# A change to a kernel

A Trainium2 kernel in raw Bass. Each change is traced through the code before it is run; then its result is given, and at the end why.

## The inputs

The reference program's inputs, by name, type and shape:

~~~text
x: float32 [4, 512, 512]
ctx_2048: float32 [4, 512, 512]
mask_BxS2_bk0: bool [4, 512]
L0_attn_q_w: float32 [512, 512]
L0_attn_q_b: float32 [512]
L0_attn_kv_w: float32 [1024, 512]
L0_attn_kv_b: float32 [1024]
L0_attn_o_w: float32 [512, 512]
L0_xattn_gamma: float32 []
L0_ffn_w_gate: float32 [2048, 512]
L0_ffn_w_up: float32 [2048, 512]
L0_ffn_w_down: float32 [512, 2048]
L1_attn_Wqkv: float32 [512, 1536]
L1_attn_bqkv: float32 [1536]
L1_attn_Wo: float32 [512, 512]
L1_attn_bo: float32 [512]
L1_ffn_gate_up_packed: int32 [2816, 64]
L1_ffn_gate_up_scales: float16 [4, 2816]
L1_ffn_down_packed: int32 [512, 176]
L1_ffn_down_scales: float16 [11, 512]
~~~

## The kernel

This version passes the check below. Parts that the changes do not touch are left out, as marked.

~~~python
from contextlib import ExitStack
import concourse.bass as bass
import numpy as np
from concourse import mybir
F32 = mybir.dt.float32
F32R = mybir.dt.float32r
BF16 = mybir.dt.bfloat16
F16 = mybir.dt.float16
I32 = mybir.dt.int32
U32 = mybir.dt.uint32
U8 = mybir.dt.uint8
U16 = mybir.dt.uint16
# ... lines 13 to 15 left out
P = 128
B, S, D = 4, 512, 512
NT = S // P
NF = D // P
LOWEST = -3.0e38
LN_EPS = 1e-5
ROUND = 1.5 * 2.0 ** 23
# ... lines 23 to 25 left out
        self.nc, self.tiles, self.names, self.stage, self.sems = nc, tiles, names, stage, []
    def sbuf(self, name, shape, dt=F32, side="left"):
        return self.tiles.enter_context(self.nc.sbuf_tensor(f"{self.stage}_{name}", shape, dt, side=side))
    def sem(self, name):
        self.sems.append(self.names.enter_context(self.nc.semaphore(f"{self.stage}_{name}")))
        return self.sems[-1]
# ... lines 32 to 38 left out
        for sem in self.sems:
# ... lines 40 to 47 left out
def transpose_tiles(pe, bank, source, ident, tiles=4):
    for k in range(tiles):
        last = pe.transpose(bank[:, k * P:(k + 1) * P], source[:, k, :], ident)
    return last
def split_matmuls(pe, bank, lhs, rhs, tiles, before=None):
# ... lines 53 to 56 left out
        last = pe.matmul(bank, lhs(a, k), rhs(c, k), start=n == 0, stop=n == len(steps) - 1)
# ... lines 58 to 60 left out
    for sem, value in waits:
# ... lines 62 to 64 left out
def wait_tile(eng, sem, b, t, per=1, k=None):
# ... lines 66 to 77 left out
        self.X, self.stats, self.mean_var = X, tiles.stats, tiles.mean_var
# ... lines 79 to 91 left out
    def scale(self, dve, b, tiles=range(NT)):
# ... lines 93 to 101 left out
        self.X, self.stats, self.mean_var = X, tiles.stats, tiles.mean_var
# ... lines 103 to 138 left out
        act.activation(self.tile(b, t), self.tile(b, t), ACT.Identity, bias=self.var[:, i:i + 1],
                       scale=self.rstd[:, i:i + 1]).then_inc(self.normed, 1)
# ... lines 141 to 149 left out
def rope_attention(nc, block, names, pairs, x_in, xT_in, qk_wT, v_w, o_wT, qk_bias, qk_bias_turned, v_bias, cos, sin, X, norm_tiles, banks, ident):
    NQ = 2 * NF
    with ExitStack() as ctx:
        m = Memory(nc, ctx, names, "rope")
        wT = m.sbuf("wT", [P, 2, NF, 2, D], F32R)
        xt = m.sbuf("xt", [P, NF, S])
        fold = m.sbuf("fold", [P, 2, NF, D], F32R)
        bias = m.sbuf("bias", [P, NQ])
        bias_turned = m.sbuf("bias_turned", [P, NQ])
        v_column = m.sbuf("v_column", [P, NF])
# ... lines 160 to 169 left out
        neg = m.sbuf("neg", [P, NT])
        total = m.sbuf("total", [P, NT])
        inverse = m.sbuf("inverse", [P, NT])
# ... lines 173 to 188 left out
        consts, v_loaded, o_loaded = (m.sem(n) for n in ("consts", "v_loaded", "o_loaded"))
# ... lines 190 to 198 left out
        v_ready, v_biased, v_high, v_low = (m.sem(n) for n in ("v_ready", "v_biased", "v_high", "v_low"))
        scores_ready, neg_ready, probs_ready, p_turned, p_high, p_low = (
            m.sem(n) for n in ("scores_ready", "neg_ready", "probs_ready", "p_turned", "p_high", "p_low"))
        out_ready, inverted = m.sem("out_ready"), m.sem("inverted")
# ... lines 203 to 244 left out
        def _(pool):
            def add(b, o):
# ... lines 247 to 468 left out
class TernaryWeights:
# ... lines 470 to 476 left out
        self.first = m.sbuf("first", [P, self.CHUNK], BF16, side="right")
        self.sums = m.sbuf("sums", [P, 3, 8], side="right")
# ... lines 479 to 483 left out
        self.ones_set, self.summed, self.totals, self.spread, self.measured, self.rated, self.clipped, self.kept = (
            m.sem(n) for n in ("ones_set", "summed", "totals", "spread", "measured", "rated", "clipped", "kept"))
# ... lines 486 to 492 left out
        columns = rows(sources[w])[:, :, c * D:(c + 1) * D] if w < 2 else rows(sources[w])[:, 4 * c:4 * c + 4]
# ... lines 494 to 501 left out
    def total(self, dve, of, n):
# ... lines 503 to 517 left out
    def shift_by_act(self, act, n):
        act.wait_ge(self.rated, n // 8 + 1)
        act.activation(self.chunks[n], self.chunks[n], ACT.Copy, scale=self.rate[:, n // 4:n // 4 + 1],
                       bias=ROUND).then_inc(self.shifted_by_act, 1)
# ... lines 522 to 535 left out
class HeadPairs:
# ... lines 537 to 539 left out
        self.ctx_in, self.X = ctx_in, X
# ... lines 541 to 568 left out
    def lows(self, pool, g):
# ... lines 570 to 576 left out
def head_attention(nc, block, names, past, pairs, start, ctxT_in, gamma_in, w_ternary, weights, X, norm_tiles, banks, ident):
    DH, NH = 64, 2
# ... lines 579 to 582 left out
    BY_ACT = (1, 3, 4, 6, 7)
# ... lines 584 to 589 left out
    with ExitStack() as ctx:
# ... lines 591 to 596 left out
        neg = m.sbuf("neg", [P, 2, TILES])
        total = m.sbuf("total", [P, 2, TILES])
        inverse = m.sbuf("inverse", [P, 2, TILES])
        spread = m.sbuf("spread", [P, 2, D])
# ... lines 601 to 607 left out
        scores_ready, neg_ready, probs_ready, p_turned, kept_by_act, kept_by_dve = (
            m.sem(n) for n in ("scores_ready", "neg_ready", "probs_ready", "p_turned", "kept_by_act", "kept_by_dve"))
        inverted, o_ready, spread_ready, spread_kept, scaled = (
            m.sem(n) for n in ("inverted", "o_ready", "spread_ready", "spread_kept", "scaled"))
# ... lines 612 to 646 left out
        def _(pool):
# ... lines 648 to 650 left out
            def add(g):
# ... lines 652 to 752 left out
        def _(pe):
            for n in range(ALL + TILES):
# ... lines 755 to 765 left out
                if g == MEANS and k == 3:
# ... lines 767 to 769 left out
                    pe.matmul(banks[7][:, 0:2], weights.ones[:], weights.sums2[:, 0:2], start=True,
                              stop=True).then_inc(weights.spread, 1)
                t = n - LAG
                if 0 <= t < ALL:
# ... lines 774 to 778 left out
                    transpose_tiles(pe, banks[3 + t % 2], probs[:, t % 4].rearrange("p (l q) -> p l q", l=NF),
                                    ident).then_inc(p_turned, 1)
                if g >= 1 and k in (4, 6):
# ... lines 782 to 794 left out
                    if f0 == 2:
                        last.then_inc(o_ready, 1)
                        pe.wait_ge(gamma_ready, 1)
                        pe.wait_ge(inverted, j + 1)
                        if j >= 1:
                            pe.wait_ge(spread_kept, j)
                        if g == MEANS:
                            pe.wait_ge(weights.measured, 1)
                        for qq in range(NF):
                            for hh in range(NH):
                                at = slice(DH * hh, DH * hh + DH)
                                one = inverse[:, j % 2, hh * NF + qq:hh * NF + qq + 1].to_broadcast([P, DH])
                                last = pe.matmul(banks[7][at, qq * P:(qq + 1) * P], one, gamma_eye[:], start=True, stop=True)
                        last.then_inc(spread_ready, 1)
            start.turn_q(pe, 0)
        return Past(norm, names, m.sems)
class TernaryStart:
# ... lines 812 to 818 left out
        self.weights, self.hadamard, self.X, self.banks, self.ident = weights, hadamard, X, banks, ident
# ... lines 820 to 835 left out
    def quantized(self, dve, t):
        i = slice(t % NT, t % NT + 1)
        x = self.X[:, t // NT, t % NT, :]
        if t == 0:
            dve.tensor_copy(self.eye16[:], self.ident).then_inc(self.eye_ready, 1)
# ... lines 841 to 844 left out
        dve.reciprocal(self.rate[:, i], self.step_x[:, i]).then_inc(self.rated, 1)
        dve.tensor_scalar(self.steps[:, t % NT], self.weights.mean[:, 0:2], self.step_x[:, i], None, ALU.mult)
        dve.wait_ge(self.rated, t + 1)
        dve.tensor_scalar(self.q32[:], x, self.rate[:, i], ROUND, ALU.mult, ALU.add).then_inc(self.q_shifted, 1)
# ... lines 849 to 853 left out
    def turn_q(self, pe, t, bank=None):
# ... lines 855 to 860 left out
    def keep_q(self, act, t, bank=None):
        act.wait_ge(self.q_turned, t + 1)
        source = (self.banks[5][:] if bank is None else bank).bitcast(BF16)
        act.activation(self.qT[:, t % 2].rearrange("p f n -> p (f n)"), source[:, 0:D], ACT.Copy).then_inc(self.qT_ready, 1)
class CausalStart:
    DH, GH = 32, 4
# ... lines 867 to 871 left out
    def __init__(self, nc, names, begin, top, gpsimd_copies, wqkv, qk_bias, X, banks, ident):
        m = self.m = Memory(nc, None, names, "causal_start")
        self.nc, self.begin, self.end, self.top, self.bottom = nc, begin, begin, top, top
        self.wqkv, self.qk_bias, self.X, self.banks, self.ident = wqkv, qk_bias, X, banks, ident
        GH = self.GH
        self.wH, self.wL = self.right("wH", [P, NF, 3 * D]), self.right("wL", [P, NF, 3 * D])
        self.raw = nc.alloc_sbuf_tensor_at("causal_raw", [P, NF, 3 * D], F32, offset=self.bottom)
        self.xT = self.right("xT", [P, 2, NF, S])
        self.qk = self.left("qk", [P, 2, 2, S], F32R)
# ... lines 881 to 890 stand in the diff
        self.bias_loaded, self.warmed, self.masks, self.scaled_bias = (
            m.sem(n) for n in ("bias_loaded", "warmed", "masks", "scaled_bias"))
# ... lines 893 to 895 left out
    def left(self, name, shape, dt=F32):
        size = -(-int(np.prod(shape[1:])) * 4 // 32) * 32
        self.end += size
        return self.nc.alloc_sbuf_tensor_at(f"causal_{name}", shape, dt, offset=self.end - size)
# ... lines 900 to 911 left out
    def load_bias(self, sp):
        sp.dma_start(self.bias[:], self.qk_bias).then_inc(self.bias_loaded, 16)
# ... lines 914 to 933 left out
    def warm(self, act):
        act.wait_ge(self.bias_loaded, 16)
        act.activation(self.extra[:, 0:1], self.bias[:, 0:1], ACT.Exp).then_inc(self.warmed, 1)
    def scale_bias(self, dve):
        dve.wait_ge(self.warmed, 1)
        dve.tensor_scalar(self.bias[:, 0:NF], self.bias[:, 0:NF], self.SCALE, None, ALU.mult).then_inc(self.scaled_bias, 1)
    def turn_x(self, pe, f):
        transpose_tiles(pe, self.banks[f], self.X[:, 0][:, :, f * P:(f + 1) * P], self.ident).then_inc(self.x_turned, 1)
    def x_highs(self, act, f):
        act.wait_ge(self.x_turned, f + 1)
        act.activation(self.xT[:, 0, f], self.banks[f][:], ACT.Copy).then_inc(self.x_high, 1)
# ... lines 945 to 950 left out
        w, at = (self.wH, self.wL), slice(j * D, j * D + P)
# ... lines 952 to 954 left out
    def high(self, act, G, j, bank):
# ... lines 956 to 958 left out
        if G:
            for copies in self.stacked[j]:
                act.wait_ge(copies, 16 * 3 * self.GH // 2 * G)
        act.activation(self.qk[:, j, 0], bank[:], ACT.Identity, bias=self.column(G, j)).then_inc(self.qk_high, 1)
    def low(self, dve, G, j, bank):
        dve.wait_ge(self.qk_high, 2 * G + j + 1)
        dve.scalar_tensor_tensor(out=self.qk[:, j, 1], in0=bank[:], scalar=self.column(G, j),
                                 in1=self.qk[:, j, 0].bitcast(F32), op0=ALU.add, op1=ALU.subtract).then_inc(self.qk_low, 1)
    def stack(self, eng, G, j, by):
        DH, to = self.DH, (self.qS, self.kS)[j]
        eng.wait_ge(self.qk_low, 2 * G + j + 1)
        for c, part in enumerate(self.PARTS[j]):
            for h in (2 * by, 2 * by + 1):
                eng.dma_start(to[DH * c:DH * c + DH, G % 2, h].bitcast(F32),
                              self.qk[DH * h:DH * h + DH, j, part].bitcast(F32)).then_inc(self.stacked[j][by], 16)
    def masked_above(self, pool):
        ones = self.qk[:, 1, 1].bitcast(F32)[:, 0:P]
        pool.memset(self.lowest[:], self.MASKED).then_inc(self.masks, 1)
# ... lines 977 to 981 left out
        pool.tensor_copy(self.mask[:], ones).then_inc(self.masks, 1)
def ternary_ffn(nc, block, names, past, start, then, w_ternary, weights, X, norm_tiles, banks, ident):
# ... lines 984 to 990 left out
    with ExitStack() as ctx:
# ... lines 992 to 1328 left out
        def _(pe):
# ... lines 1330 to 1392 left out
            def step(t):
                gate_up(t, 0)
                if t == 2:
                    pe.wait_ge(weights.totals, 2)
                    pe.matmul(banks[4][:, 0:1], weights.ones[:], weights.sums2[:, 2:3], start=True,
                              stop=True).then_inc(weights.spread, 1)
# ... lines 1399 to 1428 left out
            then.project(pe, 1)
            down(LAST - 1)
# ... lines 1431 to 1437 stand in the diff
    MASKED = first.MASKED
    TILE = (3, 3, 3, 3, 2, 2, 2, 2, 1, 1, 0)
    FIRST = (0, 1, 2, 3, 0, 1, 2, 3, 0, 2, 0)
    HEADS = (1, 1, 1, 1, 1, 1, 1, 1, 2, 2, 4)
    UNITS = ((3, 0), (3, 1), (3, 2), (3, 3), (2, 0), (2, 1), (2, 2), (1, 0), (1, 1), (0, 0))
    NU = len(UNITS) + 1
    ROW = (0, 4, 7, 9)
    TURN = (5, 6, 7, 8, 9, 10, 11, 12, 13, 14, 15)
    BY_ACT = (1, 3, 4, 5, 7, 8, 9)
# ... lines 1447 to 1451 left out
    SUMS = 3
    TURN_X = ((5, 7), (6, 6), (8, 6), (9, 7))
    COPIES = 16 * 3 * GH // 2
    LATER = (NT - 1) * GH
    with ExitStack() as ctx:
# ... lines 1457 to 1472 stand in the diff
        flat = pT[:].rearrange("p r h t -> p (r h t)")
        bo = spread[:]
        at_tile = (None, 7 * GH * P, 4 * GH * P, 0)
        def probs_of(i):
            if i == 0:
                return probs_of(2)[:, :, 0:P]
            return probs[:, at_tile[i]:at_tile[i] + (i + 1) * GH * P].rearrange("p (h s) -> p h s", h=GH)
# ... lines 1480 to 1496 stand in the diff
            b, at = divmod(n - OUT, NF * STEPS)
            t, half = divmod(at, STEPS)
# ... lines 1499 to 1506 left out
        def unit_kept(n):
            G, u = divmod(n, NU)
            first = sum(one in BY_ACT for one in range(u))
            if u in BY_ACT:
                return kept_by_act, G * len(BY_ACT) + first + 1
            return kept_by_dve, G * (NU - len(BY_ACT)) + u - first + 1
# ... lines 1513 to 1518 left out
        def stack(eng, G, j, by):
# ... lines 1520 to 1522 left out
            first.stack(eng, G, j, by)
        @block.sync
        def _(sp):
            stack(sp, 0, 0, 0)
            stack(sp, 0, 1, 0)
# ... lines 1528 to 1534 stand in the diff
                stack(sp, G, 1, 0)
                if G == NF + 5:
                    past.clear(sp, norm.var_ready)
            sp.wait_ge(qk_ready, 2 * GROUPS)
            start.load(sp)
        @block.gpsimd
        def _(pool):
            past.over(pool)
# ... lines 1543 to 1549 stand in the diff
            first.kv_lows(pool, 9)
            stack(pool, 1, 1, 1)
            first.kv_lows(pool, 11)
            for G in range(1, GROUPS + 1):
                b, g = divmod(G, NF)
                if G % NF in (2, 0):
# ... lines 1556 to 1561 left out
                    for t in (0, 1) if G % NF else (2, 3):
                        pool.tensor_tensor(X[:, past_b, t, :], X[:, past_b, t, :], o_bias[:], ALU.add).then_inc(biased, 1)
# ... lines 1564 to 1570 left out
        def _(act):
            past.over(act)
            def x_highs(b, f, bank):
                act.wait_ge(x_turned, b * NF + f + 1)
                act.activation(xT[:, 0, f], banks[bank][:], ACT.Copy).then_inc(x_high, 1)
            def keep(G, u):
                act.wait_ge(p_turned, G * NU + u + 1)
                act.wait_ge(values_done, G)
                i, j = UNITS[u]
                act.activation(pT[:, ROW[j] + i - j].rearrange("p h t -> p (h t)"), banks[3 + (G * NU + u) % 2][:],
                               ACT.Copy).then_inc(kept_by_act, 1)
            def keep_v(b, t):
                act.wait_ge(v_ready, b * NT + t + 1)
                act.wait_ge(values_done, b * NF)
                act.activation(v[:, t], banks[6 + t % 2][:], ACT.Copy).then_inc(v_kept, 1)
            def exps(n):
# ... lines 1587 to 1589 left out
                if i == 0:
                    act.wait_ge(p_turned, G * NU + 5)
                elif G:
                    act.wait_ge(p_turned, (G - 1) * NU + (None, 9, 10, 4)[i])
                for one in range(heads):
                    at = columns.start + one
                    act.activation(probs_of(i)[:, h + one], view[:, one], ACT.Exp, bias=neg[:, G % 2, at:at + 1],
# ... lines 1597 to 1605 stand in the diff
                act.activation(spread[:], banks[7][:], ACT.Copy).then_inc(spread_kept, 1)
            for n in range(GROUPS * STEPS + 10):
                G, k = divmod(n, STEPS)
                b, g = divmod(G, NF)
                for u in BY_ACT:
                    if (k - TURN[u] - 1) % STEPS == 0 and 0 <= (n - TURN[u] - 1) // STEPS < GROUPS:
                        keep((n - TURN[u] - 1) // STEPS, u)
                if G + 1 < GROUPS and k - late(G + 1) in (PROJECT[0][-1] + 1, PROJECT[1][-1] + 1):
                    first.high(act, G + 1, (PROJECT[0][-1] + 1, PROJECT[1][-1] + 1).index(k - late(G + 1)), bank_of(G + 1, (PROJECT[0][-1] + 1, PROJECT[1][-1] + 1).index(k - late(G + 1))))
# ... lines 1615 to 1626 stand in the diff
                if G >= 1 and k == 0:
                    own_weights(G - 1)
        @block.vector
        def _(dve):
# ... lines 1631 to 1635 left out
            def keep(G, u):
                dve.wait_ge(p_turned, G * NU + u + 1)
                dve.wait_ge(values_done, G)
                i, j = UNITS[u]
                dve.tensor_copy(pT[:, ROW[j] + i - j].rearrange("p h t -> p (h t)"),
                                banks[3 + (G * NU + u) % 2][:]).then_inc(kept_by_dve, 1)
            def cover(n):
# ... lines 1643 to 1645 left out
                if heads == 1:
                    dve.copy_predicated(own_tile[:, 0], mask[:], lowest[:, 0:1].to_broadcast([P, P])).then_inc(masked, 1)
                else:
                    dve.copy_predicated(own_tile, mask[:].unsqueeze(1).to_broadcast([P, heads, P]),
                                        lowest[:, 0:1].unsqueeze(1).to_broadcast([P, heads, P])).then_inc(masked, 1)
            def tops(n):
# ... lines 1652 to 1654 left out
                if i == NT - 1:
                    dve.tensor_reduce(neg[:, G % 2, columns], view, AX, ALU.max, negate=True).then_inc(neg_ready, 1)
                else:
                    dve.tensor_reduce(neg[:, G % 2, columns], view, AX, ALU.max, negate=True).then_inc(tops_ready, 1)
                if n + 1 < GROUPS * STEPS:
                    cover(n + 1)
                if i < NT - 1:
                    dve.wait_ge(tops_ready, G * (STEPS - GH) + k - GH + 1)
                    dve.tensor_scalar(neg[:, G % 2, columns], neg[:, G % 2, columns], -MASKED, None,
                                      ALU.min).then_inc(neg_ready, 1)
            def invert(G):
# ... lines 1666 to 1672 stand in the diff
                old = total[:, G % 2]
# ... lines 1674 to 1689 stand in the diff
                if G >= SLOTS:
                    dve.wait_ge(out_ready, ((G - SLOTS) // NF + 1) * NT)
                dve.tensor_tensor(oT[:, G % SLOTS], banks[5][:], spread[:], ALU.mult).then_inc(o_scaled, 1)
# ... lines 1693 to 1699 stand in the diff
                dve.tensor_tensor(X[:, b, t, :], banks[5][:], X[:, b, t, :], ALU.add).then_inc(norm.summed, 1)
            cover(0)
            for n in range(GROUPS * STEPS + 11):
# ... lines 1703 to 1721 left out
                    past.norm.scale(dve, 0, B * NT - 4 + n)
                if n == 7:
# ... lines 1724 to 1735 stand in the diff
                    invert(G - 1)
                if half == 2:
# ... lines 1738 to 1744 left out
            for t in range(NT):
                dve.wait_ge(out_ready, (B - 1) * NT + t + 1)
                dve.tensor_tensor(X[:, B - 1, t, :], banks[6 + t % 2][:], X[:, B - 1, t, :], ALU.add).then_inc(norm.summed, 1)
        @block.tensor
        def _(pe):
            w = (wH, wL)
            def turn_x(b, f, bank):
# ... lines 1752 to 1754 left out
                if bank == 7:
                    pe.wait_ge(spread_kept, b * NF - (3 if f == 0 else 2))
                elif f > 1:
                    pe.wait_ge(x_low, b * NF + f)
                transpose_tiles(pe, banks[bank], X[:, b][:, :, f * P:(f + 1) * P], ident).then_inc(x_turned, 1)
            def project(G, j, n):
                at = slice(j * D + G % NF * P, j * D + (G % NF + 1) * P)
                a, c = PASSES[n]
                if n == 0:
                    if G < NF:
                        first.wait_split(pe, j, G)
                    pe.wait_ge(x_high, (G // NF + 1) * NF)
                    pe.wait_ge(x_low, G // NF * NF + 3)
                    if bank_of(G, j) is banks[7]:
                        pe.wait_ge(spread_kept, max(G - 2, 0))
# ... lines 1770 to 1773 left out
                    if G % NF == 2 and j == 0:
                        pe.wait_ge(v_kept, G // NF * NT + 3)
# ... lines 1776 to 1781 left out
            def project_v(b, t):
                if b == 0:
                    first.wait_split(pe, 2, NF - 1)
                if t % 2:
                    pe.wait_ge(spread_kept, b * NF)
                else:
                    pe.wait_ge(qk_low, 2 * (b * NF + 2))
                if t >= 2:
                    pe.wait_ge(v_kept, b * NT + t - 1)
                split_matmuls(pe, banks[6 + t % 2][:], lambda a, k: xT[:, a, k, t * P:(t + 1) * P],
                              lambda a, k: w[a][:, k, 2 * D:3 * D], NF).then_inc(v_ready, 1)
            def sum_values(b):
                pe.wait_ge(v_kept, (b + 1) * NT)
                if b == 0:
                    pe.wait_ge(bias_kept, 1)
                pe.wait_ge(o_scaled, b * NF)
# ... lines 1798 to 1804 stand in the diff
                view, i, h, heads, _ = tile(n)
                if k == 0:
                    for copies in q_stacked + k_stacked:
                        pe.wait_ge(copies, COPIES * (G + 1))
                if n >= 3:
                    pe.wait_ge(probs_ready, exps_done(n - 3))
                for one in range(heads):
                    last = pe.matmul(view[:, one], qS[0:3 * DH, G % 2, h + one, i * P:(i + 1) * P],
                                     kS[0:3 * DH, G % 2, h + one, 0:(i + 1) * P], start=True, stop=True)
                last.then_inc(scores_ready, 1)
            def turn(G, u):
                n = G * NU + u
                i, j = UNITS[u]
                pe.wait_ge(probs_ready, G * NT * GH + GH * (NT - i))
                if n >= 2:
                    pe.wait_ge(*unit_kept(n - 2))
# ... lines 1821 to 1840 stand in the diff
                    pe.wait_ge(norm.summed, (b - 1) * NT)
                for j in range(NT):
                    for h in range(GH):
                        last = pe.matmul(banks[5][DH * h:DH * h + DH, j * P:], v[:, j, g * P + DH * h:g * P + DH * h + DH],
                                  pT[:, ROW[j]:ROW[j] + NT - j, h], start=j == 0, stop=False, skip_group_check=True)
                last.then_inc(values_done, 1)
# ... lines 1847 to 1867 stand in the diff
                    if b + 1 == B and t >= 2:
                        pe.wait_ge(norm.summed, b * NT + t - 1)
                for k in (2 * half, 2 * half + 1):
                    last = pe.matmul(banks[bank][:], oT[:, (b * NF + k) % SLOTS, t * P:(t + 1) * P], w_o[:, k], start=k == 0, stop=k == NF - 1)
                if half:
# ... lines 1873 to 1879 stand in the diff
            score(0)
            past.over(pe)
# ... lines 1882 to 1898 stand in the diff
                        tail(G - 1)
                    if k == SPREAD:
                        spread_inverse(G - 1)
                if G + 1 < GROUPS:
# ... lines 1903 to 1922 left out
        return Past(norm, names, m.sems + first.m.sems)
GU = 1408
NI = GU // P
class Fp4Weights:
# ... lines 1927 to 1971 left out
    def unpack(self, act, i):
        act.wait_ge(self.packed, i + 1)
        act.activation(self.values[:, :, i], self.bits[:, i % 2].bitcast(F16), ACT.Copy, scale=self.UNPACK).then_inc(self.unpacked, 1)
    def sort(self, act, b, t, X):
        act.activation(self.x_sorted[:, t].rearrange("p (g n j) -> p g n j", g=self.NG, n=4),
                       X[:, b, t, :].rearrange("p (g j n) -> p g n j", g=self.NG, n=4), ACT.Copy).then_inc(self.sorted_x, 1)
class MemoryStart:
    def __init__(self, nc, names, ctx_in, ctxT_in, mask_in, X, banks, ident):
        m = self.m = Memory(nc, None, names, "start")
        self.ctx_in, self.ctxT_in, self.mask_in, self.X, self.banks, self.ident = ctx_in, ctxT_in, mask_in, X, banks, ident
# ... lines 1982 to 1986 left out
        self.mask = self.place("mask", [P, S], U8)
# ... lines 1988 to 2002 left out
    def load_mask(self, sp, b):
        sp.dma_start(self.mask[:], self.mask_in[b].to_broadcast([P, S])).then_inc(self.mask_loaded, 16)
# ... lines 2005 to 2022 left out
def memory_attention(nc, block, names, past, start, weights, then, fp4_in, X, norm_tiles, banks, ident):
# ... lines 2024 to 2032 left out
    with ExitStack() as stack:
        m = Memory(nc, stack, names, "memory")
        start.room(m)
        raw_turned, raw, mask, drop, xT = start.raw_turned, start.raw, start.mask, start.drop, start.xT
# ... lines 2037 to 2044 left out
        neg = m.sbuf("neg", [P, NT])
        warmed = m.sbuf("warmed", [P, 1])
        total = m.sbuf("total", [P, NT])
        inverse = m.sbuf("inverse", [P, NT])
# ... lines 2049 to 2054 left out
        scores_ready, tops_ready, neg_ready, probs_ready, p_turned, p_high, p_low = (
            m.sem(n) for n in ("scores_ready", "tops_ready", "neg_ready", "probs_ready", "p_turned", "p_high", "p_low"))
        inverted, factors, read = (m.sem(n) for n in ("inverted", "factors", "read"))
# ... lines 2058 to 2188 left out
        def _(dve):
# ... lines 2190 to 2220 left out
            def add(s):
# ... lines 2222 to 2258 left out
        def _(pe):
# ... lines 2260 to 2271 left out
            def score(s):
                b = s // NT
                pe.wait_ge(x_low, s + 1)
                pe.wait_ge(key_low, NF * (b + 1))
                if s >= 2:
                    pe.wait_ge(tops_ready, s - 1)
                split_matmuls(pe, banks[2 + s % 2][:], lambda a, k: xT[:, s % 2, a, k], lambda a, k: keys[b % 2][:, a, k],
                              NF).then_inc(scores_ready, 1)
# ... lines 2280 to 2316 left out
        self.weights, self.d_packed, self.d_scales, self.banks, self.ident = weights, d_packed, d_scales, banks, ident
# ... lines 2318 to 2343 left out
def fp4_ffn(nc, block, names, past, start, weights, out, X, norm_tiles, banks, ident):
# ... lines 2345 to 2347 left out
    STEPS = B * NI
# ... lines 2349 to 2351 left out
    with ExitStack() as stack:
# ... lines 2353 to 2362 left out
        inverse = m.sbuf("inverse", [P, NT])
        sums, distances = m.sbuf("sums", [P, NT]), m.sbuf("distances", [P, NT])
# ... lines 2365 to 2459 left out
        def _(act):
# ... lines 2461 to 2466 left out
            def first(n):
# ... lines 2468 to 2534 left out
        def _(dve):
# ... lines 2536 to 2581 left out
            def add(k):
# ... lines 2583 to 2716 left out
def decoder_kernel(nc, ins, out):
    with ExitStack() as ctx:
        X = ctx.enter_context(nc.sbuf_tensor("X", [P, B, NT, D], F32))
        eye = ctx.enter_context(nc.sbuf_tensor("eye", [P, P], F32))
        norm_tiles = [NormTiles(nc, ctx, n) for n in range(2)]
        banks = [ctx.enter_context(nc.psum_tensor(f"bank{n}", [P, 512], F32)) for n in range(8)]
        ident = eye[:]
        eye_ready = ctx.enter_context(nc.semaphore("eye_ready"))
        gpsimd_copies = [ctx.enter_context(nc.semaphore(f"{x}_stacked_by_gpsimd")) for x in "qk"]
        with nc.Block() as block:
# ... lines 2727 to 2743 left out
            with ExitStack() as shared:
# ... lines 2745 to 2754 left out
                causal_start = CausalStart(nc, causal_names, ternary_start.begin, top, gpsimd_copies, i["wqkv"], i["causal_bias"], X, banks, ident)
                ternary = ternary_ffn(nc, block, ternary_names, heads, ternary_start, causal_start, w_ternary, weights, X, norm_tiles[0], banks, ident)
                heads.names.close()
            ternary.sems += weights.m.sems + ternary_start.m.sems
# ... lines 2759 to 2765 stand in the diff
                weights = Fp4Weights(nc, shared, names())
                fp4_in = (i["gu_packed"], i["gu_scales"])
                fp4_names = names()
                fp4_start = Fp4Start(nc, fp4_names, weights, i["d_packed"], i["d_scales"], banks, ident)
                memory = memory_attention(nc, block, memory_names, causal, start, weights, fp4_start, fp4_in, X, norm_tiles[0], banks, ident)
# ... lines 2771 to 2779 left out
def rope_tables():
# ... lines 2781 to 2783 left out
    cos, sin = np.cos(angles).astype(np.float32), np.sin(angles).astype(np.float32)
    return np.concatenate([cos, cos]), np.concatenate([-sin, sin])
def hadamard(n):
    h = np.ones((1, 1), np.float32)
    while h.shape[0] < n:
# ... lines 2789 to 2803 stand in the diff
    gu_order = np.stack([order, order + GU], axis=1).reshape(-1)
    gu_halfwords = ca(a["L1_ffn_gate_up_packed"]).view(np.uint16)[gu_order]
    d_halfwords = ca(a["L1_ffn_down_packed"]).view(np.uint16).T
    d_rows = [np.arange(P), P + np.arange(P)] + [
        np.concatenate([2 * P + np.arange(96), 2 * P + 32 * j + np.arange(32)]) for j in range(3)]
    d_groups = np.stack([r[::32] // 32 for r in d_rows])
    return {
# ... lines 2811 to 2814 left out
        "x": ca(a["x"]), "xT": ca(a["x"].transpose(0, 2, 1)),
        "ctx": ca(a["ctx_2048"]), "ctxT": ca(a["ctx_2048"].transpose(0, 2, 1)),
        "gamma": ca(a["L0_xattn_gamma"]).reshape(1, 1),
        "w_gate": ca(a["L0_ffn_w_gate"].T), "w_up": ca(a["L0_ffn_w_up"].T), "w_down": ca(a["L0_ffn_w_down"].T),
# ... lines 2819 to 2825 stand in the diff
        "v_bias": ca(a["L0_attn_kv_b"][D:].reshape(NF, P).T), "cos": ca(cos), "sin": ca(sin),
    }
def kernel(**inputs):
# ... lines 2829 to 2835 stand in the diff
    decoder_kernel(nc, ins, out)
    result = run_bass_kernel_spmd(nc, [{f"in_{name}": a for name, a in arrays.items()}], core_ids=[0])
    return result.results[0]["out"]
~~~

## The check

Each version is built for the chip and then run in the instruction-level simulator with its race detector on. The run must end, and the outputs must be finite and agree with the reference within bounds. A version can fail by a data race, a semaphore race, a deadlock, NaN or inf, wrong values, a read of memory that it has not written, or a refusal by the build. The simulator fills memory that was never written with NaN and refuses most reads of bytes that still belong to an earlier tile.

## Change 1, to the kernel above

~~~diff
--- before.py
+++ after.py
@@ -881,10 +881,7 @@
         self.bias, self.extra = self.left("bias", [P, 2 * NF]), self.left("extra", [P, NT * GH])
         self.mask, self.lowest = self.left("mask", [P, P], I32), self.left("lowest", [P, 1])
         self.neg, self.total = self.left("neg", [P, 2, NT * GH]), self.left("total", [P, 2, NT * GH])
-        self.weight = self.left("weight", [P, (NT - 1) * NT * GH])
-        self.count, self.inverse = self.left("count", [P, NT * GH]), self.left("inverse", [P, NT * GH])
-        self.v_column, self.weightT = self.left("v_column", [P, NF]), self.left("weightT", [P, (NT - 1) * P])
-        self.step_in = self.left("step_in", [P, NT - 1, (NT - 1) * GH])
+        self.count, self.v_column = self.left("count", [P, NT * GH]), self.left("v_column", [P, NF])
         self.end = begin + TernaryStart.SIZE
         self.qS, self.kS = self.left("qS", [P, 2, GH, S], F32R), self.left("kS", [P, 2, GH, S], F32R)
         self.w_loaded = [m.sem(f"w_loaded_{n}") for n in range(len(self.PIECES))]
@@ -1431,7 +1428,7 @@
             turn_y(LAST)
             down(LAST)
         return Past(norm, names, m.sems)
-def causal_attention(nc, block, names, past, first, start, v_bias, wo, bo_row, later, own_head, X, norm_tiles, banks, ident):
+def causal_attention(nc, block, names, past, first, start, v_bias, wo, bo_row, later, own_head, inverse_head, low_rows, X, norm_tiles, banks, ident):
     DH, GH = first.DH, first.GH
     GROUPS = B * NF
     STEPS = 11
@@ -1457,16 +1454,18 @@
         m = Memory(nc, ctx, names, "causal")
         first.room(m)
         wH, wL, xT, qS, kS = first.wH, first.wL, first.xT, first.qS, first.kS
-        mask, lowest, neg, total, weight = first.mask, first.lowest, first.neg, first.total, first.weight
-        count, extra, inverse, v_column, wT = first.count, first.extra, first.inverse, first.v_column, first.weightT
-        step_in = first.step_in
+        mask, lowest, neg, total = first.mask, first.lowest, first.neg, first.total
+        count, extra, v_column = first.count, first.extra, first.v_column
+        step_in = m.sbuf("step_in", [P, NT - 1, P])
+        own, of_head, lows = m.sbuf("own", [P, P]), m.sbuf("of_head", [P, P], F32R), m.sbuf("lows", [P, 2])
+        cols, cols_top = m.sbuf("cols", [P, P]), m.sbuf("cols_top", [P, P], F32R)
+        colsT = m.sbuf("colsT", [P, NT, P], F32R)
         w_o = m.sbuf("w_o", [P, NF, D])
         o_bias = m.sbuf("o_bias", [P, D])
         v = m.sbuf("v", [P, NT, D])
         probs = m.sbuf("probs", [P, GH * 9 * P])
         pT = m.sbuf("pT", [P, 10, GH, P])
-        tails_own = m.sbuf("tails_own", [64, D])
-        tails, own = tails_own[0:LATER], tails_own[32:32 + LATER]
+        tails = m.sbuf("tails", [P, D], F32R)
         spread = m.sbuf("spread", [P, S])
         oT = m.sbuf("oT", [P, SLOTS, S])
         norm = Norm(m, X, norm_tiles)
@@ -1480,17 +1479,19 @@
         wo_loaded, consts, counts, bias_ready, bias_kept, biased = (
             m.sem(n) for n in ("wo_loaded", "consts", "counts", "bias_ready", "bias_kept", "biased"))
         x_turned, x_high, x_low, qk_ready, qk_low = first.x_turned, first.x_high, first.x_low, first.qk_ready, first.qk_low
-        v_ready, v_kept, sums_ready, tails_kept = (m.sem(n) for n in ("v_ready", "v_kept", "sums_ready", "tails_kept"))
+        v_ready, v_kept, sums_ready, tails_ready, tails_high, tails_kept = (
+            m.sem(n) for n in ("v_ready", "v_kept", "sums_ready", "tails_ready", "tails_high", "tails_kept"))
         (q_stacked, k_stacked) = first.stacked
         scores_ready, masked, tops_ready, neg_ready, probs_ready, p_turned, kept_by_act, kept_by_dve = (
             m.sem(n) for n in ("scores_ready", "masked", "tops_ready", "neg_ready", "probs_ready", "p_turned",
                                "kept_by_act", "kept_by_dve"))
-        weights_ready, counted, wholed, inverted, spread_ready, spread_kept = (
-            m.sem(n) for n in ("weights_ready", "counted", "wholed", "inverted", "spread_ready", "spread_kept"))
+        weights_ready, counted, wholed, inverted, cols_high, spread_ready, spread_kept, table_ready = (
+            m.sem(n) for n in ("weights_ready", "counted", "wholed", "inverted", "cols_high", "spread_ready", "spread_kept",
+                               "table_ready"))
         values_done, o_ready, o_scaled, out_ready = (m.sem(n) for n in ("values_done", "o_ready", "o_scaled", "out_ready"))
         later_tiles = slice(0, LATER)
-        padded = weight[:, 0:(NT - 1) * LATER].rearrange("p (i c) -> p i c", c=LATER)
-        own_columns = weight[:].rearrange("p (i c) -> p i c", c=LATER + GH)[:, :, 0:GH]
+        copies_of = cols[:].rearrange("p (i c h) -> p i c h", i=NT, h=GH)
+        own_columns, inverse_columns = copies_of[:, 0:NT - 1, 0:3], copies_of[:, :, 3:5]
         def by_tile(columns):
             return columns.rearrange("p (i h) -> p i h", h=GH)
         def out_at(n):
@@ -1528,7 +1529,7 @@
             past.over(sp)
             sp.dma_start(w_o[:], rows(wo)).then_inc(wo_loaded, 16)
             for to, source in ((v_column[:], v_bias), (bo, bo_row.to_broadcast([P, D])),
-                               (step_in[:], later[:, :, 0:LATER]), (own, own_head[0:LATER])):
+                               (step_in[:], later), (own[:], own_head), (oT[:, 0, 0:P], inverse_head), (lows[:], low_rows)):
                 sp.dma_start(to, source).then_inc(consts, 16)
             for G in range(1, GROUPS):
                 stack(sp, G, 0, 0)
@@ -1543,7 +1544,8 @@
             past.norm.root(pool, 0, B * NT - 1)
             for i in range(NT):
                 pool.memset(count[:, i * GH:(i + 1) * GH], float(P * (NT - 1 - i))).then_inc(counts, 1)
-            pool.memset(weight[:], 0.0).then_inc(counts, 1)
+            pool.memset(cols[:], 0.0).then_inc(counts, 1)
+            pool.memset(colsT[:].bitcast(F32), 0.0).then_inc(counts, 1)
             for n in (4, 5, 6, 7):
                 first.kv_lows(pool, n)
             stack(pool, 1, 0, 1)
@@ -1597,9 +1599,18 @@
                                    accum_out=total[:, G % 2, at:at + 1]).then_inc(probs_ready, 1)
             def own_weights(G):
                 act.wait_ge(*((counted, G) if G else (counts, NT + 1)))
-                act.activation(own_columns, by_tile(neg[:, G % 2, later_tiles]), ACT.Exp,
-                               bias=lowest[:, 0:1]).then_inc(weights_ready, 1)
+                act.wait_ge(p_turned, G * NU)
+                act.activation(own_columns, by_tile(neg[:, G % 2, later_tiles]).unsqueeze(2).to_broadcast([P, NT - 1, 3, GH]),
+                               ACT.Exp, bias=lowest[:, 0:1]).then_inc(weights_ready, 1)
+            def col_highs(G):
+                act.wait_ge(p_turned, (G + 1) * NU)
+                act.wait_ge(spread_ready, G)
+                act.activation(cols_top[:], banks[3 + ((G + 1) * NU - 1) % 2][:, 0:P], ACT.Copy).then_inc(cols_high, 1)
+            def tail_highs(b):
+                act.wait_ge(tails_ready, b + 1)
+                act.activation(tails[:], spread[:], ACT.Copy).then_inc(tails_high, 1)
             def keep_spread(G):
+                act.wait_ge(tails_kept, G // NF + 1)
                 act.wait_ge(spread_ready, G + 1)
                 if G >= 1:
                     act.wait_ge(o_scaled, G)
@@ -1615,12 +1626,19 @@
                 for f in range(NF):
                     if b + 1 < B and n - b * NF * STEPS == 2 * STEPS + TURN_X[f][0] + 1:
                         x_highs(b + 1, f, TURN_X[f][1])
+                if G >= 1 and k == TURN[NU - 1] + 1 - STEPS:
+                    col_highs(G - 1)
                 if G >= 1 and k == SPREAD + 1:
                     keep_spread(G - 1)
                 if G < GROUPS:
                     exps(n)
+                if g == 1 and k == SUMS + 1 and G < GROUPS:
+                    tail_highs(b)
                 if n < 8:
                     first.w_highs(act, n + 4)
+                if n == 8:
+                    act.wait_ge(consts, 16 * 6)
+                    act.activation(of_head[:], oT[:, 0, 0:P], ACT.Copy).then_inc(table_ready, 1)
                 for t in range(NT):
                     if g == (VALUE[t] + 1) // STEPS and k == (VALUE[t] + 1) % STEPS and G < GROUPS:
                         keep_v(b, t)
@@ -1666,7 +1684,7 @@
                 if G == 0:
                     dve.wait_ge(counts, NT + 1)
                 dve.wait_ge(weights_ready, G + 1)
-                dve.tensor_tensor(by_tile(extra[:, later_tiles]), own_columns, by_tile(count[:, later_tiles]),
+                dve.tensor_tensor(by_tile(extra[:, later_tiles]), own_columns[:, :, 0], by_tile(count[:, later_tiles]),
                                   ALU.mult).then_inc(counted, 1)
                 dve.wait_ge(counted, G + 1)
                 dve.wait_ge(probs_ready, (G + 1) * NT * GH)
@@ -1674,16 +1692,21 @@
                 dve.tensor_tensor(old[:, later_tiles], old[:, later_tiles], extra[:, later_tiles],
                                   ALU.add).then_inc(wholed, 1)
                 dve.wait_ge(wholed, G + 1)
-                if G >= 1:
-                    dve.wait_ge(spread_ready, G)
-                dve.reciprocal(inverse[:], old).then_inc(inverted, 1)
+                dve.wait_ge(p_turned, G * NU)
+                dve.reciprocal(inverse_columns, by_tile(old).unsqueeze(2).to_broadcast([P, NT, 2, GH])).then_inc(inverted, 1)
             def keep_bias():
                 dve.wait_ge(bias_ready, 1)
                 dve.tensor_tensor(o_bias[:], banks[5][:], bo, ALU.add).then_inc(bias_kept, 1)
-            def keep_weights(G):
-                dve.wait_ge(p_turned, (G + 1) * NU)
-                dve.wait_ge(o_ready, G)
-                dve.tensor_copy(wT[0:LATER], banks[3 + ((G + 1) * NU - 1) % 2][0:LATER, 0:(NT - 1) * P]).then_inc(kept_by_dve, 1)
+            def col_lows(G):
+                dve.wait_ge(cols_high, G + 1)
+                if G == 0:
+                    dve.wait_ge(counts, NT + 2)
+                bank = banks[3 + ((G + 1) * NU - 1) % 2]
+                for i in range(NT):
+                    rows_of = slice(DH * i, DH * i + DH)
+                    last = dve.scalar_tensor_tensor(colsT[rows_of, i], cols_top[rows_of].bitcast(F32), lows[rows_of, 0:1],
+                                                    bank[rows_of, 0:P], ALU.mult, ALU.add)
+                last.then_inc(kept_by_dve, 1)
             def scale_output(G):
                 dve.wait_ge(spread_kept, G + 1)
                 dve.wait_ge(o_ready, G + 1)
@@ -1693,7 +1716,12 @@
             def keep_tails(b):
                 dve.wait_ge(sums_ready, b + 1)
                 dve.wait_ge(o_ready, b * NF)
-                dve.tensor_tensor(tails, banks[5][0:LATER], own, ALU.mult).then_inc(tails_kept, 1)
+                dve.tensor_tensor(spread[:].rearrange("p (g c) -> p g c", g=NF), banks[5][:].rearrange("p (g c) -> p g c", g=NF),
+                                  own[:].unsqueeze(1).to_broadcast([P, NF, P]), ALU.mult).then_inc(tails_ready, 1)
+            def tail_lows(b):
+                dve.wait_ge(tails_high, b + 1)
+                dve.scalar_tensor_tensor(tails[:], tails[:].bitcast(F32), lows[:, 1:2], spread[:], ALU.mult,
+                                         ALU.add).then_inc(tails_kept, 1)
             def add_output(b, t):
                 dve.wait_ge(biased, (b + 1) * NT)
                 dve.wait_ge(out_ready, b * NT + t + 1)
@@ -1724,12 +1752,14 @@
                     keep_bias()
                 if g == 1 and k == SUMS + 1 and G < GROUPS:
                     keep_tails(b)
+                if g == 1 and k == SUMS + 2 and G < GROUPS:
+                    tail_lows(b)
                 for f in range(NF):
                     if b + 1 < B and n - b * NF * STEPS == 2 * STEPS + TURN_X[f][0] + 1:
                         x_lows(b + 1, f, TURN_X[f][1])
                 if G >= 1:
                     if k == TURN[NU - 1] + 1 - STEPS:
-                        keep_weights(G - 1)
+                        col_lows(G - 1)
                     if k == SPREAD + 2:
                         scale_output(G - 1)
                 if G >= 1 and k == INVERT:
@@ -1798,7 +1828,7 @@
                 if b:
                     pe.wait_ge(norm.summed, (b - 1) * NT + 1)
                 for j in range(NT - 1):
-                    last = pe.matmul(banks[5][0:LATER], step_in[:, j], v[:, j + 1], start=j == 0, stop=j == NT - 2)
+                    last = pe.matmul(banks[5][:], step_in[:, j], v[:, j + 1], start=j == 0, stop=j == NT - 2)
                 last.then_inc(sums_ready, 1)
             def score(n):
                 G, k = divmod(n, STEPS)
@@ -1821,20 +1851,19 @@
                 for h in range(GH):
                     last = pe.transpose(banks[3 + n % 2][:, h * P:(h + 1) * P], probs_of(i)[:, h, j * P:(j + 1) * P], ident)
                 last.then_inc(p_turned, 1)
-            def turn_weights(G):
+            def turn_columns(G):
                 n = G * NU + NU - 1
                 pe.wait_ge(weights_ready, G + 1)
+                pe.wait_ge(inverted, G + 1)
                 pe.wait_ge(*unit_kept(n - 2))
-                for i in range(NT - 1):
-                    last = pe.transpose(banks[3 + n % 2][0:LATER, i * P:(i + 1) * P], padded[:, i], ident)
-                last.then_inc(p_turned, 1)
+                pe.transpose(banks[3 + n % 2][:, 0:P], cols[:], ident).then_inc(p_turned, 1)
             def values(G):
                 b, g = divmod(G, NF)
                 pe.wait_ge(*unit_kept(G * NU + 8))
                 pe.wait_ge(*unit_kept(G * NU + 9))
                 pe.wait_ge(v_kept, (b + 1) * NT)
                 pe.wait_ge(o_scaled, G)
-                pe.wait_ge(tails_kept, b + 1)
+                pe.wait_ge(tails_ready, b + 1)
                 if b and g:
                     pe.wait_ge(norm.summed, (b - 1) * NT + g + 1)
                 if b >= 2 and g == 0:
@@ -1847,21 +1876,20 @@
             def tail(G):
                 g = G % NF
                 pe.wait_ge(*unit_kept(G * NU + NU - 1))
-                pe.matmul(banks[5][:, 0:(NT - 1) * P], tails[:, g * P:(g + 1) * P], wT[0:LATER], start=False, stop=True,
+                pe.wait_ge(tails_kept, G // NF + 1)
+                pe.matmul(banks[5][:, 0:(NT - 1) * P], tails[:, g * P:(g + 1) * P], colsT[:, 0:NT - 1], start=False, stop=True,
                           skip_group_check=True).then_inc(o_ready, 1)
             def spread_inverse(G):
-                pe.wait_ge(inverted, G + 1)
+                pe.wait_ge(*unit_kept(G * NU + NU - 1))
+                if G == 0:
+                    pe.wait_ge(table_ready, 1)
                 pe.wait_ge(spread_kept, G)
                 pe.wait_ge(qk_low, min(2 * (G + 3), 2 * GROUPS))
                 if G % NF == 0:
                     pe.wait_ge(v_kept, (G // NF + 1) * NT)
                 if G % NF == 1 and G // NF + 1 < B:
                     pe.wait_ge(x_low, (G // NF + 1) * NF + 1)
-                for i in range(NT):
-                    for h in range(GH):
-                        one = inverse[:, i * GH + h:i * GH + h + 1].to_broadcast([P, DH])
-                        last = pe.matmul(banks[7][DH * h:DH * h + DH, i * P:(i + 1) * P], one, ident, start=True, stop=True)
-                last.then_inc(spread_ready, 1)
+                pe.matmul(banks[7][:], of_head[:], colsT[:], start=True, stop=True).then_inc(spread_ready, 1)
             def output(b, t, bank, half):
                 if half == 0:
                     pe.wait_ge(o_scaled, (b + 1) * NF + (t if b + 1 < B else 0))
@@ -1873,7 +1901,7 @@
                     last.then_inc(out_ready, 1)
             def fold_bias():
                 pe.wait_ge(wo_loaded, 16)
-                pe.wait_ge(consts, 16 * 4)
+                pe.wait_ge(consts, 16 * 6)
                 for k in range(NF):
                     last = pe.matmul(banks[5][:], v_column[:, k:k + 1].to_broadcast([P, P]), w_o[:, k], start=k == 0, stop=k == NF - 1)
                 last.then_inc(bias_ready, 1)
@@ -1882,17 +1910,17 @@
             for n in range(GROUPS * STEPS + 9):
                 G, k = divmod(n, STEPS)
                 b, g = divmod(G, NF)
-                if n + 1 < GROUPS * STEPS:
-                    score(n + 1)
                 past_b, t, half = out_at(n)
                 if half < 2:
                     output(past_b, t, 5, half)
+                if n + 1 < GROUPS * STEPS:
+                    score(n + 1)
                 for u in range(NU - 1):
                     if (k - TURN[u]) % STEPS == 0 and 0 <= (n - TURN[u]) // STEPS < GROUPS:
                         turn((n - TURN[u]) // STEPS, u)
                 if G >= 1:
                     if k == TURN[NU - 1] - STEPS:
-                        turn_weights(G - 1)
+                        turn_columns(G - 1)
                     if k == VALUES:
                         values(G - 1)
                     if k == TAIL:
@@ -2759,7 +2787,7 @@
             memory_names = names()
             start = MemoryStart(nc, memory_names, i["ctx"], i["ctxT"], i["mask"], X, banks, ident)
             causal = causal_attention(nc, block, causal_names, ternary, causal_start, start, i["causal_v_bias"], i["wo"], i["bo"],
-                                      i["later"], i["own_head"], X, norm_tiles[1], banks, ident)
+                                      i["later"], i["own_head"], i["inverse_head"], i["low_rows"], X, norm_tiles[1], banks, ident)
             ternary.names.close()
             weight_names.close()
             with ExitStack() as shared:
@@ -2789,15 +2817,23 @@
         h = np.block([[h, h], [h, -h]])
     return h
 def causal_tables():
-    later, own_head = np.zeros((P, NT - 1, P), np.float32), np.zeros((P, D), np.float32)
-    for i in range(NT - 1):
+    later, own_head, inverse_head = np.zeros((P, NT - 1, P), np.float32), np.zeros((P, P), np.float32), np.zeros((P, P), np.float32)
+    low_rows = np.zeros((P, 2), np.float32)
+    for i in range(NT):
         for h in range(4):
-            later[:, i:, i * 4 + h] = 1
-            own_head[i * 4 + h] = np.arange(D) // 32 % 4 == h
-    return later, own_head
+            for copy in range(5):
+                row = 32 * i + 4 * copy + h
+                if copy < 3 and i < NT - 1:
+                    later[:, i:, row] = 1
+                    own_head[row] = np.arange(P) // 32 == h
+                if copy >= 3:
+                    inverse_head[row] = np.arange(P) // 32 == h
+                low_rows[row, 0] = -1.0 if copy in (2, 4) else 0.0
+                low_rows[row, 1] = -1.0 if copy == 1 else 0.0
+    return later, own_head, inverse_head, low_rows
 def lay_out(a):
     cos, sin = (np.stack([t * np.float32(P ** -0.5), t], axis=1) for t in rope_tables())
-    later, own_head = causal_tables()
+    later, own_head, inverse_head, low_rows = causal_tables()
     ca = np.ascontiguousarray
     qk_bias = np.concatenate([a["L0_attn_q_b"], a["L0_attn_kv_b"][:D]]).reshape(2 * NF, P)
     order = hidden_order()
@@ -2819,7 +2855,7 @@
         "hadamard": hadamard(P),
         "wqkv": ca(a["L1_attn_Wqkv"]), "causal_bias": ca(a["L1_attn_bqkv"][:2 * D].reshape(2 * NF, P).T),
         "causal_v_bias": ca(a["L1_attn_bqkv"][2 * D:].reshape(NF, P).T), "wo": ca(a["L1_attn_Wo"]),
-        "bo": ca(a["L1_attn_bo"][None]), "later": later, "own_head": own_head,
+        "bo": ca(a["L1_attn_bo"][None]), "later": later, "own_head": own_head, "inverse_head": inverse_head, "low_rows": low_rows,
         "mask": ca(a["mask_BxS2_bk0"])[:, None],
         "q_wT": ca(a["L0_attn_q_w"].T), "k_wT": ca(a["L0_attn_kv_w"][:D].T), "v_w": ca(a["L0_attn_kv_w"][D:]), "o_wT": ca(a["L0_attn_o_w"].T),
         "qk_bias": ca(qk_bias.T), "qk_bias_turned": ca(np.roll(qk_bias, P // 2, axis=1).T),
@@ -2829,7 +2865,7 @@
     from concourse.bacc import Bacc
     from concourse.bass_utils import run_bass_kernel_spmd
     arrays = lay_out({name: np.asarray(value) for name, value in inputs.items()})
-    nc = Bacc("TRN2", target_bir_lowering=False, num_devices=1, dynamic_dma_scratch_size=8192)
+    nc = Bacc("TRN2", target_bir_lowering=False, num_devices=1, dynamic_dma_scratch_size=4096)
     ins = {name: nc.dram_tensor(f"in_{name}", a.shape, mybir.dt.from_np(a.dtype), kind="ExternalInput").ap()
            for name, a in arrays.items()}
     out = nc.dram_tensor("out", (B, S, D), F32, kind="ExternalOutput").ap()
~~~

### Trace

1. The hunks, in order:
- 881: drops `weight`, `inverse`, `weightT`, `step_in` from the left area; `self.end` is reset afterwards.
- 1431, 2759, 2819: pass `inverse_head` and `low_rows` through.
- 1457: new tiles `step_in` [P,3,P], `own`, `lows`, `cols`; F32R tiles `of_head`, `cols_top`, `colsT` [P,4,P], `tails` [P,D].
- 1480: semaphores `tails_ready`, `tails_high`, `cols_high`, `table_ready`; `cols` viewed as (i=4, c=8, h=4).
- 1528: six DMAs on `consts`, one into `oT[:, 0, 0:P]`.
- 1543: two memsets; `counts` ends at 6.
- 1597, 1615: ScalarE `col_highs`, `tail_highs`, the `of_head` copy; new waits.
- 1666 to 1724: the reciprocal writes `cols`; `col_lows`, `tail_lows`; `keep_tails` writes `spread`.
- 1798 to 1873: full-width sums in bank 5, one transpose, one spread matmul into bank 7, `consts` 96.
- 1882: `output` moves ahead of `score(n + 1)`.
- 2789: new tables. 2829: scratch 8192 to 4096.

2. Values. Row `32i+4c+h` of the transposed `cols` holds the weight for c=0..2 (i<3) and the inverse for c=3,4; the rest is the memset zero. `col_lows` computes `cols_top * lows[:,0] + bank`. With 0 that gives the value rounded on its F32R write (high part); with −1, at c=2 and 4, the remainder. `tail_lows` gives the remainder at c=1 only. The tail matmul therefore sums high·high, low·high and high·low. `of_head` selects c=3,4 of head h for output partitions 32h..32h+31. `colsT[rows_of, i]` is written only on diagonal blocks, so columns i·128.. see block i alone. `own` broadcast over g equals the old `D // 32 % 4 == h`, and `later[:, i:, row]` keeps the old rule. The factor 0 multiplies finite numbers only. The arithmetic matches the old result.

3. First writes. `cols` is memset as increment 5 of `counts`; `own_weights(0)` and `invert(0)` wait for `NT + 1` = 5. `colsT` is increment 6, and `col_lows(0)` waits for `NT + 2`. Could increment 6 stand in for 5? The Trainium skill, GPSIMD Engine Reference, says each core takes instructions in turn and an instruction completes when all eight cores are done; every core finishes memset 5 before 6, so the count of 5 names the `cols` memset. `own` and `lows` reach VectorE through `keep_bias` (n=7), which waits for `bias_ready`, raised after `consts` = 96; their first uses are at n=15 and 16. Both `consts` waits are at the full 96.

4. Is `oT` slot 0 overwritten before the table is copied? `scale_output(0)` waits for `spread_kept` 1, `keep_spread(0)` for `spread_ready` 1, and `spread_inverse(0)` for `table_ready` 1, which the copy raises. The chain holds.

5. `cols` reuse. `p_turned` runs: turns u=0..9 of group G at offsets 5..14, then `turn_columns(G)` at offset 15, which is k=4 of step group G+1, before `turn(G+1, 0)` at k=5. It is increment 11(G+1). `own_weights(G)` and the reciprocal both wait for `G * NU`: 0, 11 for G=1, 165 for G=15. That is the previous transpose of `cols`. The transpose waits for `weights_ready` and `inverted` at G+1. The VectorE read of `own_columns[:, :, 0]` stays covered by `counted`.

6. Bank 3/4 and `colsT`. For G=0, n=10 gives bank 3; `col_highs` uses 3+(11−1)%2 = 3. For G=1, n=21 gives bank 4 on both sides. ScalarE reads first, VectorE after `cols_high`, so they never share the bank in time. The next writer, n+2, waits for `unit_kept(n)`: u=10, seven units by ScalarE, value 4G+4 on `kept_by_dve`, raised by the last of the four `col_lows` instructions. The Trainium skill, PSUM — Partial Sum Buffer, gives VectorE a strict FIFO queue; whether the last one's completion covers the three before it is the thinnest link here. `cols_top` is rewritten after `spread_ready` G, which followed `col_lows(G-1)`. The dropped wait `o_ready` G guarded the tail's read: `tail(G-1)` is issued a step group before `turn_columns(G)`, and the same page states that matmuls complete in program order, so `p_turned` covers it.

7. `spread` has a new writer. `keep_tails(b)` (step 4b+1, k=4) waits for `sums_ready`; `sum_values(b)` waits for `o_scaled` = 4b, the read by `scale_output(4b-1)`, and for b=0 for `bias_kept`, the read of `bo`. The next writer, `keep_spread(4b)`, waits for `tails_kept` b+1, after both readers. `tails` is rewritten by `tail_highs(b)` after `tails_ready`, behind `o_ready` = 4b, which is `tail(4b-1)`. Bank 5 goes to `values` after `tails_ready`, the end of its read. `tail` gains its own `tails_kept` wait. Every edge has a line.

8. Cycles. TensorE at k=4 now needs `invert(G)`; `col_lows(G)` at k=5 stands ahead of `invert` in the VectorE body. `INVERT` ≥ 5 would deadlock; `INVERT` ≤ 4 is free, since `score(n + 1)` is issued before the turns. `spread_inverse` needs `col_lows` at k=5, so `SPREAD` ≥ 5 is required. `output` half 0 waits for `scale_output(4b+3+t)`; if that fell in the same step n behind `tops(n)`, the moved `score(n + 1)` would block. The printed `norm.summed` wait in `sum_values` only places output tile 0 between k=`SPREAD`+2 and k=3 of the next group. `INVERT`, `SPREAD`, `TAIL` and `OUT` are in lines left out. The printed chain sums (TensorE), `keep_tails` (k=4), `tail_highs` (k=4), `tail_lows` (k=5) points forward only. All three loops reach G=16, k=5.

9. Operand legality. In `col_lows`, `cols_top`, `lows` and the output start at the same partition 0, 32, 64 or 96, with one PSUM input. GpSimd touches SBUF only. Both new matmuls have F32R on both sides, K=128, and 384 or 512 columns within one bank. The tail matmul has `start=False` onto columns that `values` wrote in all four quadrants, so it accumulates. The new broadcast operands are [P,3,3,4], [P,4,2,4] and, for `own`, [P,4,128], matching their outputs. On an F32 memset feeding an F32R matmul, the Trainium skill does not say; zero is exact in either form.

10. Space. The new tiles take 1536+512+512+512+512+2048 = 5632 bytes plus `lows`; `tails` stays 2048. The scratch gives back 4096, so net growth is about 1.5 KiB. The total cannot be formed. Whether 4096 bytes of descriptor scratch serve the GpSimd copies of 32 partitions cannot be settled from the printed lines.

11. Weighing. No printed line yields a certain fault. Possible ones rank as: a refusal for space or scratch (step 10), then a deadlock through unseen constants (step 8), then a race flagged on the first three `col_lows` instructions. The riskiest new access is `keep_tails` writing `spread`, closed by `pe.wait_ge(o_scaled, b * NF)` before it and `act.wait_ge(tails_kept, G // NF + 1)` after it. The version is expected to pass.

Verdict before the run: it passes the check (chance of passing: 64 in 100).

### Result

The version passed the check. It also gave the right result on a Trainium2 chip.

## Why change 1 passed

A near version failed with a data race:

~~~text
PsumBankConflict: PSUM bank conflict (core 0): PE WRITE(bank5) and the earlier PE WRITE(bank5) both use PSUM bank 5, partitions 0-31, and nothing orders them: the earlier instruction is PE instruction #3903 and engine PE is only synchronized with PE instructions through #3877. PSUM collision: two Tensor Engine matmuls from different row tiles (stationary operands at SBUF partitions 0 and 32, tiling mode 32x128) write the same PSUM bank quadrant (partitions 0-127 and 0-127) without ordering. The PE array runs different row tiles of one tiling mode concurrently; on trn2 this is NRT error 1004 (PSUM_COLLISION) at 4 or more fp32 columns per matmul and silently wrong sums at 1-2 columns.
[cut]
~~~

From that version to this one:

~~~diff
--- before.py
+++ after.py
@@ -1460,5 +1460,5 @@
         own, of_head, lows = m.sbuf("own", [P, P]), m.sbuf("of_head", [P, P], F32R), m.sbuf("lows", [P, 2])
         cols, cols_top = m.sbuf("cols", [P, P]), m.sbuf("cols_top", [P, P], F32R)
-        colsT = m.sbuf("colsT", [P, P], F32R)
+        colsT = m.sbuf("colsT", [P, NT, P], F32R)
         w_o = m.sbuf("w_o", [P, NF, D])
         o_bias = m.sbuf("o_bias", [P, D])
@@ -1546,4 +1546,5 @@
                 pool.memset(count[:, i * GH:(i + 1) * GH], float(P * (NT - 1 - i))).then_inc(counts, 1)
             pool.memset(cols[:], 0.0).then_inc(counts, 1)
+            pool.memset(colsT[:].bitcast(F32), 0.0).then_inc(counts, 1)
             for n in (4, 5, 6, 7):
                 first.kv_lows(pool, n)
@@ -1699,6 +1700,12 @@
             def col_lows(G):
                 dve.wait_ge(cols_high, G + 1)
-                dve.scalar_tensor_tensor(colsT[:], cols_top[:].bitcast(F32), lows[:, 0:1],
-                                         banks[3 + ((G + 1) * NU - 1) % 2][:, 0:P], ALU.mult, ALU.add).then_inc(kept_by_dve, 1)
+                if G == 0:
+                    dve.wait_ge(counts, NT + 2)
+                bank = banks[3 + ((G + 1) * NU - 1) % 2]
+                for i in range(NT):
+                    rows_of = slice(DH * i, DH * i + DH)
+                    last = dve.scalar_tensor_tensor(colsT[rows_of, i], cols_top[rows_of].bitcast(F32), lows[rows_of, 0:1],
+                                                    bank[rows_of, 0:P], ALU.mult, ALU.add)
+                last.then_inc(kept_by_dve, 1)
             def scale_output(G):
                 dve.wait_ge(spread_kept, G + 1)
@@ -1871,9 +1878,6 @@
                 pe.wait_ge(*unit_kept(G * NU + NU - 1))
                 pe.wait_ge(tails_kept, G // NF + 1)
-                for i in range(NT - 1):
-                    rows_of = slice(DH * i, DH * i + DH)
-                    last = pe.matmul(banks[5][:, i * P:(i + 1) * P], tails[rows_of, g * P:(g + 1) * P], colsT[rows_of], start=False,
-                                     stop=i == NT - 2, skip_group_check=True)
-                last.then_inc(o_ready, 1)
+                pe.matmul(banks[5][:, 0:(NT - 1) * P], tails[:, g * P:(g + 1) * P], colsT[:, 0:NT - 1], start=False, stop=True,
+                          skip_group_check=True).then_inc(o_ready, 1)
             def spread_inverse(G):
                 pe.wait_ge(*unit_kept(G * NU + NU - 1))
@@ -1886,8 +1890,5 @@
                 if G % NF == 1 and G // NF + 1 < B:
                     pe.wait_ge(x_low, (G // NF + 1) * NF + 1)
-                for i in range(NT):
-                    rows_of = slice(DH * i, DH * i + DH)
-                    last = pe.matmul(banks[7][:, i * P:(i + 1) * P], of_head[rows_of], colsT[rows_of], start=True, stop=True)
-                last.then_inc(spread_ready, 1)
+                pe.matmul(banks[7][:], of_head[:], colsT[:], start=True, stop=True).then_inc(spread_ready, 1)
             def output(b, t, bank, half):
                 if half == 0:
~~~

The easiest place to break was the way `tail` and `spread_inverse` use the 32-row blocks of the transposed `cols` (three in `tail`, four in `spread_inverse`). The near version kept `colsT` as `[P, P]` and issued one matmul per block, with stationary operand `tails[rows_of, g * P:(g + 1) * P]` starting at partitions 0, 32 and 64. Each wrote its own columns of `banks[5]` on all 128 partitions. The deciding rule comes from the Trainium skill, PSUM — Partial Sum Buffer, and the message agrees with it: TensorE runs different row tiles of one tiling mode concurrently, so two of them may not write one bank quadrant unordered. The message names bank 5 and operands at partitions 0 and 32, which match blocks i=0 and i=1 of that loop. The four matmuls into `banks[7]` had the same form; no message shows them.

The passing version moves the block split to VectorE. `colsT` is `[P, NT, P]`, zeroed by `pool.memset(colsT[:].bitcast(F32), 0.0)`. `col_lows` fills only `colsT[rows_of, i]`, after `dve.wait_ge(counts, NT + 2)`, the sixth increment. The zeros remove the other blocks' terms, so one K=128 matmul serves each bank: 384 columns in `tail`, 512 in `spread_inverse`. The kernel before the change also had a single matmul in `tail`, and split `banks[7]` by output partition, not by row tile.

The trace in hindsight. The forecast was right. Steps 2, 3 and 9 decided it: diagonal blocks in a zeroed `colsT`, the wait for `counts` = 6, and single K=128 matmuls within one bank. The trace did not name the row-tile collision that this layout avoids; step 11 ranked the `spread` write as riskiest. Step 8 rested on left-out lines (`INVERT`, `SPREAD`, `TAIL`, `OUT`), and step 10 could not form the space total. The result settles the space, the 4096-byte scratch, the deadlock doubt, the F32 memset under an F32R matmul, and that the race detector accepts one increment on the last `col_lows` instruction.

To carry over. When a change packs data into 32-partition blocks for matmuls, check the start partition of each stationary operand: matmuls from different row tiles of one tiling mode must not write the same PSUM bank quadrant unordered, even at disjoint columns. A zeroed block-diagonal moving operand with one K=128 matmul avoids the case, provided its first writer waits for the memset.
